# A change to a kernel

A Trainium2 kernel in Tile for eight cores. Each change is traced through the code before it is run; then its result is given, and at the end why.

## The inputs

From the reference program:

~~~python
kernel_name = 'mk_cond_seq_d2_seqx_r4_d69f15'
~~~

The reference program's inputs, by name, type and shape, before any split over the cores:

~~~text
x: bfloat16 [16, 256, 256]
cond_1024: bfloat16 [16, 256]
condB_cfgscale: bfloat16 [16]
L0_cond_norm_in_w: bfloat16 [256]
L0_cond_pre_w: bfloat16 [256, 256]
L0_cond_harm_w: bfloat16 [256, 16]
L0_cond_harm_b: bfloat16 [256]
L0_cond_style_w: bfloat16 [256, 256]
L0_cond_merge_w: bfloat16 [256, 512]
L0_cond_merge_b: bfloat16 [256]
L0_cond_ffn_w1: bfloat16 [1024, 256]
L0_cond_ffn_b1: bfloat16 [1024]
L0_cond_ffn_w2: bfloat16 [256, 1024]
L0_cond_ffn_b2: bfloat16 [256]
L0_cond_norm_out_w: bfloat16 [256]
L1_cond_W_ada: bfloat16 [256, 256]
L1_cond_b_ada: bfloat16 [256]
L1_cond_ln1_g: bfloat16 [256]
L1_cond_ln1_b: bfloat16 [256]
L1_cond_Wqkv: bfloat16 [3072, 256]
L1_cond_qn_g: bfloat16 [64]
L1_cond_qn_b: bfloat16 [64]
L1_cond_kn_g: bfloat16 [64]
L1_cond_kn_b: bfloat16 [64]
L1_cond_Wout: bfloat16 [256, 1024]
L1_cond_mlp_g: bfloat16 [256]
L1_cond_mlp_b: bfloat16 [256]
L1_cond_Wgate: bfloat16 [8, 256]
L1_cond_fc1s: bfloat16 [8, 1024, 256]
L1_cond_b1s: bfloat16 [8, 1024]
L1_cond_fc2s: bfloat16 [8, 256, 1024]
L1_cond_b2s: bfloat16 [8, 256]
~~~

## The kernel

This version passes the check below. Parts that the changes do not touch are left out, as marked.

~~~python
import numpy as np
import ml_dtypes
import concourse.bass as bass
from concourse import mybir
from concourse.libnrt import ArmIdentity, get_fabric
F32 = mybir.dt.float32
F16 = mybir.dt.float16
BF = mybir.dt.bfloat16
AF = mybir.ActivationFunctionType
OP = mybir.AluOpType
AX = mybir.AxisListType
ENG = mybir.EngineType
GROUPS = [list(range(8))]
CORES = ("core_a", "core_b", "hbm")
NPASS = 6
CAP = 96
NPC = 4
LAG = 8
RATE = 1
ND = 1
PACE = (1, 1, 1, 2, 2, 3)
def input_shard_spec():
    return {
        "x": (CORES, None, None),
        "cond_1024": (CORES, None),
        "condB_cfgscale": (CORES,),
        "L1_cond_fc1s": (CORES, None, None),
        "L1_cond_fc2s": (CORES, None, None),
        "L0_cond_ffn_w1": (CORES, None),
        "L0_cond_ffn_w2": (None, CORES),
        "L1_cond_Wout": (None, CORES),
    }
def _bf(a):
    return np.ascontiguousarray(a).astype(ml_dtypes.bfloat16)
def _consts():
    p = np.arange(128)
    ident = np.eye(128, dtype=np.float32)
    cent = np.eye(128, dtype=np.float32) - (p[:, None] // 64 == p[None, :] // 64) / 64.0
    T = 256
# ... lines 40 to 68 left out
    maskr = ((p % 16)[:, None] == np.arange(16)[None, :]).astype(np.float16)
    return _bf(cb1), _bf(cb2), _bf(selT.reshape(16, -1)), np.ascontiguousarray(cf), np.ascontiguousarray(maskr)
def kernel(tc, ins, outs):
    nc = tc.nc
    out = outs[0]
    PE, ACT, DVE, POOL, SP = nc.tensor, nc.scalar, nc.vector, nc.gpsimd, nc.sync
# ... lines 75 to 80 left out
    with tc.sbuf_pool(name="keep", bufs=1) as kp:
        def K(shape, dt, name):
            return kp.tile(shape, dt, name=name)
        CB1 = K([128, cb1_np.shape[1]], BF, "CB1")
        CB2 = K([128, cb2_np.shape[1]], BF, "CB2")
        CF = K([128, cf_np.shape[1]], F32, "CF")
        MR = K([128, 16], F16, "MR")
        b2all = K([8, 256], BF, "b2all")
        EXPO = K([128, 3], F32, "EXPO")
        E6, E5, ONE = EXPO[:, 0:1], EXPO[:, 1:2], EXPO[:, 2:3]
        VB = K([128, 24], F32, "VB")
        B1S = K([128, 64], F32, "B1S")
        tok = K([128, 4, 264], F32, "tok")
        gme = K([128, 8, 4], F32, "gme")
        gmx = K([128, 8, 4], F32, "gmx")
        gm = gme[:].rearrange("p e n -> p n e")
        WALL = K([128, 8, 4096], BF, "WALL")
        tokn = K([128, 4, 256], BF, "tokn")
        IDB, ONES, HST = CB1[:, 0:128], CB1[:, 640:768], CB1[0:16, 768:1024]
        FOLD = CB1[:, 128:640].rearrange("p (k t) -> p k t", k=2)
        CENT, TRI = CB2[:, 0:128], CB2[:, 128:256]
        SEL = CB2[:, 256:416]
        IOTAB = CB2[:, 416 : 416 + CAP]
        IDF, THR0, CPS, STEP = CF[:, 0:128], CF[:, 128:129], CF[:, 129 : 129 + NPASS], CF[:, 129 + NPASS : 129 + 2 * NPASS]
        SLOT = CF[0:CAP, 129 + 2 * NPASS : 130 + 2 * NPASS]
        B1, B2, BADA, LG, LB, MG, MLB = VB[:, 0:8], VB[:, 8:10], VB[:, 10:12], VB[:, 12:14], VB[:, 14:16], VB[:, 16:18], VB[:, 18:20]
        QB = VB[:, 20:21]
        fpool = tc.sbuf_pool(name="fr", bufs=1)
        fp = fpool.__enter__()
        fwork = tc.sbuf_pool(name="fw", bufs=2)
        wk = [fwork.__enter__()]
        front = tc.psum_pool(name="ps", bufs=1)
        ps = front.__enter__()
        share = {
            "aTa": "a", "q0": "a", "aTb": "b", "q1": "b", "LA": "c", "k0": "c", "LB": "d", "k1": "d",
# ... lines 116 to 118 left out
        def T(shape, dt, name):
            return fp.tile(shape, dt, name=name, tag=share.get(name, name))
        def W(shape, dt, tag, bufs=None):
            return wk[0].tile(shape, dt, name=tag, tag=tag, bufs=bufs)
        def A(shape=(128, 512), dt=F32):
            return ps.tile(list(shape), dt, name="A", tag="A", bufs=6)
# ... lines 125 to 135 left out
        SELT = SELTt[:].rearrange("p (t m) -> p t m", t=16)
        xt = T([128, 4, 256], BF, "xt")
        def vec(eng, tile_, row, key, n):
            eng.dma_start(out=tile_[row : row + n, :], in_=ins[key][:].rearrange("(c p) -> c p", p=128))
        def row(eng, dst, key):
            eng.dma_start(out=dst, in_=ins[key][:].rearrange("(o d) -> o d", o=1))
        def load_w(eng, name, key, ot, inn, pat="(t p) i -> p t i"):
            t = T([128, ot, inn], BF, name)
            eng.dma_start(out=t[:], in_=ins[key].rearrange(pat, p=128))
            return t
        TABLE = "natural_log_exp_and_others"
        ACT.preload_act_table_set(TABLE)
# ... lines 148 to 150 left out
        for _ in range(6):
            PE.matmul(pe_up[:], lhsT=sE[:, 0:128], rhs=sE[:], start=True, stop=True)
        for t_ in wrow + [b2row, SELTt]:
            DVE.memset(t_[:], 0.0)
# ... lines 155 to 200 left out
        def evac(dst, src, eng=None, scale=None, bias=None):
# ... lines 202 to 204 left out
            if eng == "v":
# ... lines 206 to 209 left out
                elif scale is None:
                    DVE.tensor_scalar(dst, src, bias, None, OP.add)
                else:
                    DVE.tensor_scalar(dst, src, scale, bias, OP.mult, OP.add)
            else:
                if scale is None and bias is None:
                    ACT.copy(dst, src)
                else:
                    ACT.activation(dst, src, AF.Identity, bias=0.0 if bias is None else bias, scale=1.0 if scale is None else scale)
        def transpose_rows(dst, src, ot, kc, scale=None, rhs=None, t0=0, eng=None):
            step = 8 if rhs is None else 4
            for c in range(kc):
                for g in range(0, ot, step):
                    n = min(step, ot - g)
                    pt = A([128, n, 128], BF if rhs is None else F32)
                    for i in range(n):
                        blk = src[:, t0 + g + i, c * 128 : (c + 1) * 128]
                        if rhs is None:
                            PE.transpose(pt[:, i, :], blk, IDB)
                        else:
                            PE.matmul(pt[:, i, :], lhsT=blk, rhs=rhs, start=True, stop=True)
                    evac(dst[:, c, g * 128 : (g + n) * 128], pt[:].rearrange("p n o -> p (n o)"), eng, scale=None if scale is None else scale(c))
                    yield
        def transpose_cols(dst, src, kc):
            for g in range(0, kc, 4):
                n = min(4, kc - g)
                pt = A([128, n, 256], BF)
                for i in range(n):
                    for o in range(2):
                        PE.transpose(pt[:, i, o * 128 : (o + 1) * 128], src[:, o, (g + i) * 128 : (g + i + 1) * 128], IDB)
                evac(dst[:, g : g + n, 0:256], pt[:])
                yield
        def rsqrt(dst, src, eps_, op=OP.add, tmp=None):
            tmp = dst if tmp is None else tmp
            if op == OP.max:
                DVE.tensor_scalar(tmp, src, eps_, None, op)
                ACT.activation(tmp, tmp, AF.Ln)
            else:
                ACT.activation(tmp, src, AF.Ln, bias=(E6 if eps_ == 1e-6 else E5)[0 : tmp.shape[0], :])
            ACT.activation(dst, tmp, AF.Exp, scale=-0.5)
        DVE.memset(EXPO[:, 0:1], 1e-6)
        DVE.memset(EXPO[:, 1:2], 1e-5)
        DVE.memset(EXPO[:, 2:3], 1.0)
        XR = T([128, 2, 264], BF, "XR")
        WGT = XR[:, :, 256:264]
        DVE.memset(XR[:], 0.0)
        VA = T([128, 10], F32, "VA")
        COND, NIW, HB, NOW = VA[:, 0:4], VA[:, 4:6], VA[:, 6:8], VA[:, 8:10]
# ... lines 258 to 263 left out
        SH1 = T([128, 8, 520], BF, "SH1")
        SH2 = T([128, 8, 1032], BF, "SH2")
        condT = T([128, 2, 2], BF, "condT")
        tgb = T([128, 2, 2], BF, "tgb")
# ... lines 268 to 271 left out
        FS = T([128, 4096], BF, "FS")
        def prep_gate():
            ph = A([16, 256], BF)
            for o in range(2):
                PE.transpose(ph[:, o * 128 : (o + 1) * 128], harm[:, o, :], IDB)
            hwT = T([16, 256], BF, "hwT")
            DVE.tensor_copy(hwT[:], ph[:])
# ... lines 279 to 282 left out
            for c in range(2):
                PE.matmul(pg[:, c, :], lhsT=hwT[:, c * 128 : (c + 1) * 128], rhs=HST, start=True, stop=True)
            yield from transpose_rows(preT, pre_n, 2, 2, scale=lambda c: NIW[:, c : c + 1], eng="v")
            for c in range(2):
# ... lines 287 to 292 left out
        def prep_dir():
            yield from transpose_rows(styT, sty_n, 2, 2, eng="v")
            ptg = A([128, 2, 2], F32)
            for m in range(2):
                for c in range(2):
                    PE.matmul(ptg[:, m, :], lhsT=styT[:, c, m * 128 : (m + 1) * 128], rhs=condT[:, c, :], start=(c == 0), stop=(c == 1))
            DVE.tensor_copy(tgb[:], ptg[:])
            ACT.activation(tsqb[:], ptg[:], AF.Square)
            ACT.activation(sg[:], condT[:], AF.Exp, scale=-1.0)
            prep_xr()
            yield
        def prep_target():
            pts = A([128, 2], F32)
            for c in range(2):
                PE.matmul(pts[:], lhsT=ONES, rhs=tsqb[:, c, :], start=(c == 0), stop=(c == 1))
            rsqrt(rnt[:], pts[:], 1e-24, OP.max, rnt[:])
            DVE.tensor_scalar(cfgh[:], cfgb[:], 2.0, -2.0, OP.min, OP.max)
            DVE.tensor_scalar(cfgh[:], cfgh[:], 0.5, None, OP.mult)
            DVE.tensor_scalar(omc[:], cfgh[:], -1.0, 1.0, OP.mult, OP.add)
            DVE.scalar_tensor_tensor(rnt[:], rnt[:], -1.0, cfgh[:], OP.mult, OP.mult)
            yield
        def prep_row():
            for b in range(2):
                pr = A([1, 256], F32)
                for c in range(2):
                    PE.matmul(pr[:], lhsT=tgb[:, c, b : b + 1], rhs=mrgT[:, 2 + c, :], start=(c == 0), stop=(c == 1))
                ACT.copy(wrow[b][0:1, :], pr[:])
            yield
        def prep_xr():
            pw = A([128, 2, 8], BF)
            for c in range(2):
                PE.transpose(pw[:, c, :], wg_n[:, c * 128 : (c + 1) * 128], IDB[0:8, 0:8])
            for c in range(2):
                DVE.tensor_copy(XR[:, c, c * 128 : (c + 1) * 128], IDB)
            DVE.tensor_copy(XR[:, :, 256:264], pw[:])
        def prep_share():
            p1 = A([128, 4, 128], BF)
            for c in range(2):
                PE.transpose(p1[:, c, :], w1p[:, c * 128 : (c + 1) * 128], IDB)
            for o in range(2):
                PE.transpose(p1[:, 2 + o, :], w2p[:, o, :], IDB)
            for c in range(2):
                ACT.activation(OWN1[:, c * 128 : (c + 1) * 128], p1[:, c, :], AF.Copy, scale=NOW[:, c : c + 1])
            ACT.copy(OWN1[:, 256:512], p1[:, 2:4, :].rearrange("p n o -> p (n o)"))
            pg = A([128, 8], F32)
            for c in range(2):
# ... lines 339 to 341 left out
        def prep_share2():
            pq = A([128, 4, 128], F32)
            for i in range(2):
                for c in range(2):
                    PE.matmul(pq[:, 2 * i + c, :], lhsT=qkvp[:, i, c * 128 : (c + 1) * 128], rhs=CENT, start=True, stop=True)
            evac(OWN2[:, 0:512], pq[:].rearrange("p n o -> p (n o)"), "s")
            p2 = A([128, 4, 128], BF)
            for c in range(2):
                PE.transpose(p2[:, c, :], qkvp[:, 2, c * 128 : (c + 1) * 128], IDB)
            for o in range(2):
                PE.transpose(p2[:, 2 + o, :], wop[:, o, :], IDB)
            ACT.copy(OWN2[:, 512:1024], p2[:].rearrange("p n o -> p (n o)"))
            po = A([128, 8], F32)
            for c in range(2):
                PE.matmul(po[:], lhsT=wop[:, c, :], rhs=WGT[:, c, :], start=(c == 0), stop=(c == 1))
            DVE.tensor_copy(OWN2[:, 1024:1032], po[:])
            with tc.collective(replica_groups=GROUPS, shared_outs=[SH1[:], SH2[:]], sems=2) as cc:
                i0 = cc.remote_dma_broadcast_einops(SH1[:], OWN1[:], remote_sem=cc.sems[0], repeat="R p f -> S p R f")
                i1 = cc.remote_dma_broadcast_einops(SH2[:], OWN2[:], remote_sem=cc.sems[1], repeat="R p f -> S p R f")
                cc.wait_inc(cc.sems[0], i0, acquire=[SH1[:]])
                cc.wait_inc(cc.sems[1], i1, acquire=[SH2[:]])
            yield
        def prep_ffn():
            pvb = A([128, 22], BF)
            PE.transpose(pvb[:], vpb[:], IDB[0:22, 0:22])
            DVE.tensor_copy(VB[:, 0:22], pvb[:])
            b2c = T([128, 2], BF, "b2c")
            DVE.tensor_copy(b2c[:], B2)
            pb2 = A([1, 8], F32)
            for c in range(2):
                PE.matmul(pb2[:], lhsT=b2c[:, c : c + 1], rhs=WGT[:, c, :], start=(c == 0), stop=(c == 1))
            DVE.tensor_copy(b2row[0:1, 256:264], pb2[:])
            yield
        def prep_shift():
            DVE.tensor_scalar(sg[:], sg[:], 1.0, None, OP.add)
            DVE.reciprocal(sg[:], sg[:])
            sil = T([128, 2, 2], BF, "sil")
# ... lines 379 to 385 left out
            lbb = T([128, 2], F32, "lbb")
            DVE.tensor_tensor(lbb[:], LB, BADA, OP.add)
            for m in range(2):
                DVE.tensor_scalar(sh[:, m, :], psh[:, m, :], lbb[:, m : m + 1], None, OP.add)
            yield
        def prep_gains():
            v_ = SELTt[0:16, 0:1024].rearrange("p (a d) -> p a d", d=64)
            for i in range(2):
                DVE.tensor_tensor(v_, v_, gains[:, i : i + 1, :].broadcast_to([16, 16, 64]), OP.mult)
            DVE.tensor_scalar(VB[:, 22:23], QB, VB[:, 21:22], 0.125, OP.mult, OP.mult)
            yield
        def prep_out():
            pvc = A([128, 64], BF)
            PE.transpose(pvc[:], vpc[:], IDB[0:64, 0:64])
            DVE.tensor_copy(B1S[:], pvc[:])
            yield
        def prep_fs(q):
            pt = A([128, 8, 128], BF)
            for i in range(8):
                if q < 2:
                    PE.transpose(pt[:, i, :], f1_n[:, i, q * 128 : (q + 1) * 128], IDB)
                else:
                    PE.transpose(pt[:, i, :], f2_n[:, i % 2, ((q - 2) * 4 + i // 2) * 128 : ((q - 2) * 4 + i // 2 + 1) * 128], IDB)
            yield
            DVE.tensor_copy(FS[:, q * 1024 : (q + 1) * 1024], pt[:].rearrange("p n o -> p (n o)"))
            yield
        def prep_expert():
            with tc.collective(replica_groups=GROUPS, shared_outs=[WALL[:]], sems=1) as cc:
                i0 = cc.remote_dma_broadcast_einops(WALL[:], FS[:], remote_sem=cc.sems[0], repeat="R p f -> S p R f")
                cc.wait_inc(cc.sems[0], i0, acquire=[WALL[:]])
        def background():
            pv = A([128, 10], BF)
            PE.transpose(pv[:], vpa[:], IDB[0:10, 0:10])
            DVE.tensor_copy(VA[:], pv[:])
            DVE.tensor_copy(condT[:].rearrange("p c b -> p b c"), COND.rearrange("p (b c) -> p b c", b=2))
# ... lines 421 to 450 left out
        def fill(n):
            for _ in range(n):
                done.add(next(bg, "end"))
        def need(name):
            while name not in done:
                fill(1)
        QA, QBB, QC, QD = (T([128, 2, 2, 512], BF, n) for n in ("LA", "LB", "LC", "LD"))
# ... lines 458 to 461 left out
        HB_ = (slice(0, 256), slice(256, 512))
        def lead():
# ... lines 464 to 474 left out
            for c in range(2):
                for j in range(4):
                    PE.transpose(px[:, c, j * 128 : (j + 1) * 128], xt[:, j, c * 128 : (c + 1) * 128], IDB)
            evac(xT[:], px[:], "v")
            for b in range(2):
# ... lines 480 to 483 left out
                evac(fT[:, :, HB_[b]], pf[:], "v" if b else "s")
                if not b:
                    fill(1)
            need("gate")
# ... lines 488 to 504 left out
            sc = W([128, 512], F32, "sc", 1)
            oms = W([128, 512], BF, "oms", 1)
            for b in range(2):
                DVE.tensor_scalar(rg[:, HB_[b]], pqs[:, HB_[b]], 1e-24, None, OP.max)
# ... lines 509 to 515 left out
            for b in range(2):
                h = HB_[b]
                DVE.scalar_tensor_tensor(sc[:, h], pd[:, h], rnt[:, b : b + 1], rg[:, h], OP.mult, OP.mult)
                DVE.tensor_scalar(oms[:, h], sc[:, h], omc[:, b : b + 1], None, OP.add)
                DVE.tensor_tensor(u[:, :, h], gT[:, :, h], oms[:, h].rearrange("p (o t) -> p o t", o=1).broadcast_to([128, 2, 256]), OP.mult)
            need("target")
            for b in range(2):
                DVE.tensor_scalar(sE[0:1, HB_[b]], sc[0:1, HB_[b]], -1.0, cfgh[0:1, b : b + 1], OP.mult, OP.add)
            for m in range(2):
                for c in range(2):
# ... lines 526 to 532 left out
            for m in range(2):
                PE.matmul(pr[:], lhsT=ONES, rhs=ysq[:, m, :], start=(m == 0), stop=(m == 1))
            ry = W([128, 512], BF, "oms", 1)
            ryf = W([128, 512], F32, "rg", 1)
            for b in range(2):
# ... lines 538 to 556 left out
        ZR = T([128, 2, 8, 2, 2, 1], F32, "ZR")
        redo = {}
        late = []
        def chain(b):
            x1, st, mv = (T([128, 2, w], F32, f"{n}{b}") for n, w in (("x1", 264), ("st", 6), ("mv", 2)))
            r1 = T([128, 2], F32, f"r1{b}")
            hn = T([128, 2, 256], BF, f"hn{b}")
            for n in range(2):
                pn = A([128, 264], F32)
                tt = slice(b * 256 + n * 128, b * 256 + (n + 1) * 128)
                PE.matmul(pn[:], lhsT=ONES, rhs=b2row[:], start=True, stop=False)
                for c in range(2):
                    PE.matmul(pn[:], lhsT=xT[:, c, tt], rhs=XR[:, c, :], start=False, stop=False)
# ... lines 570 to 574 left out
                DVE.bn_aggr(mv[:, n, :], st[:, n, :])
                evac(x1[:, n, :], pn[:], "s")
            rsqrt(r1[:], mv[:, :, 1], 1e-5)
            for n in range(2):
                DVE.tensor_scalar(hn[:, n, :], x1[:, n, 0:256], mv[:, n, 0:1], r1[:, n : n + 1], OP.subtract, OP.mult)
            yield 1
            hT = T([128, 2, 256], BF, f"hT{b}")
            phn = A([128, 2, 256], BF)
            for c in range(2):
                for n in range(2):
                    PE.transpose(phn[:, c, n * 128 : (n + 1) * 128], hn[:, n, c * 128 : (c + 1) * 128], IDB)
            for c in range(2):
                evac(hT[:, c, :], phn[:, c, :], "v", scale=LG[:, c : c + 1], bias=sh[:, c, b : b + 1])
            yield 1
            qh = T([128, 8, 256], BF, f"q{b}")
            kh = T([128, 8, 256], BF, f"k{b}")
            def qk(tp):
                return (qh if tp < 4 else kh)[:, 2 * (tp % 4) : 2 * (tp % 4) + 2, :]
            pvar = [None, None]
            sqs = []
            rB = [T([128, 256], BF, f"rB{i}{b}") for i in range(2)]
            def variance(tp):
                j = tp // 4
                if tp % 4 == 0:
                    pvar[j] = ps.tile([128, 256], F32, name="V", tag="V", bufs=2)
                for i in range(2):
                    t = 2 * (tp % 4) + i
                    PE.matmul(pvar[j][:], lhsT=SEL[:, 30 - 2 * t : 158 - 2 * t], rhs=sqs[tp][:, i, :], start=(t == 0), stop=(t == 7))
                if tp % 4 == 3:
                    rBf = W([128, 256], F32, "rBf", 1)
                    rsqrt(rB[j][:], pvar[j][:], 1e-5, tmp=rBf[:])
            def scale_pair(tp):
                pb = A([128, 2, 256])
                for i in range(2):
                    PE.matmul(pb[:, i, :], lhsT=SELT[:, 2 * tp + i, :], rhs=rB[tp // 4][:], start=True, stop=True)
                v_ = qk(tp)
                DVE.tensor_tensor(v_, pb[:], v_, OP.mult)
                if tp < 4:
                    DVE.tensor_scalar(v_, v_, VB[:, 22:23], None, OP.add)
            for tp in range(8):
                wo_ = 0 if tp < 4 else 256
                pq = A([128, 2, 256])
                for i in range(2):
                    m = (tp % 4) * 2 + i
                    for c in range(2):
                        PE.matmul(pq[:, i, :], lhsT=SH2[:, m, wo_ + c * 128 : wo_ + (c + 1) * 128], rhs=hT[:, c, :], start=(c == 0), stop=(c == 1))
                evac(qk(tp), pq[:], "s")
                sq = W([128, 2, 256], BF, "sq", 4)
# ... lines 623 to 631 left out
            variance(6)
            vS = T([128, 2, 16, 66], BF, f"vS{b}")
            POOL.memset(vS[:, :, :, 64:66], 1.0)
            for n in range(2):
                for hf in range(2):
                    pvv = A([128, 8, 64], F32)
                    for c in range(2):
                        PE.matmul(pvv[:].rearrange("p (r h) d -> p r (h d)", r=4), lhsT=hT[:, c, n * 128 : (n + 1) * 128], rhs=SH2[:, 4 * hf : 4 * hf + 4, 512 + c * 128 : 640 + c * 128], start=(c == 0), stop=(c == 1))
                    evac(vS[:, n, hf * 8 : (hf + 1) * 8, 0:64], pvv[:])
                    if not n:
                        if not hf:
                            variance(7)
                        else:
                            scale_pair(1)
                    else:
                        if not hf:
                            scale_pair(4)
                        else:
                            scale_pair(5)
                    yield 1
            oS = T([128, 2, 1024], BF, f"oS{b}")
            Ps = {}
            oT = T([128, 8, 256], BF, f"oT{b}")
            pw_ = []
            def flip_oT(t0):
                pt = A([128, 2, 256], BF)
                for t in range(2):
                    for n in range(2):
                        PE.transpose(pt[:, t, n * 128 : (n + 1) * 128], oS[:, n, (t0 + t) * 128 : (t0 + t + 1) * 128], IDB)
                evac(oT[:, t0 : t0 + 2, :], pt[:], "v" if t0 % 4 else "s")
            def project(t0):
                for n in range(2):
                    if t0 == 0:
                        pw_.append(A([128, 264], F32) if b else ps.tile([128, 264], F32, name="V", tag="V", bufs=2))
                    for t in range(t0, t0 + 2):
                        PE.matmul(pw_[n][:], lhsT=oT[:, t, n * 128 : (n + 1) * 128], rhs=SH2[:, t, 768:1032], start=(t == 0), stop=(t == 7))
            def attend(t):
                s = [A([128, 2, 256]) for _ in range(2)]
                for mt in range(2):
                    for hh in range(2):
                        PE.matmul(
                            s[hh][:, mt, :],
                            lhsT=kh[hh * 64 : hh * 64 + 64, t, mt * 128 : (mt + 1) * 128],
                            rhs=qh[hh * 64 : hh * 64 + 64, t, :],
                            start=True, stop=True,
                        )
                P = W([128, 2, 2, 256], BF, "P", 5)
                for hh in range(2):
                    ACT.activation(P[:, hh], s[hh][:], AF.Exp)
                Ps[t] = P
            def weigh(t):
                P = Ps[t]
                po = A([128, 2, 2, 66], F32)
                for nt in range(2):
                    for hh in range(2):
                        for mt in range(2):
                            PE.matmul(
                                po[:, nt, hh, :],
                                lhsT=P[:, hh, mt, nt * 128 : (nt + 1) * 128],
                                rhs=vS[:, mt, 2 * t + hh, :],
                                start=(mt == 0), stop=(mt == 1),
                            )
                rz = ZR[:, b, t]
                DVE.reciprocal(rz, po[:, :, :, 64:65])
                for nt in range(2):
                    DVE.tensor_tensor(
                        oS[:, nt, t * 128 : (t + 1) * 128].rearrange("p (h d) -> p h d", h=2),
                        po[:, nt, :, 0:64], rz[:, nt].broadcast_to([128, 2, 64]), OP.mult)
            for t in range(8):
                attend(t)
                if t < 2:
                    scale_pair(t + 2)
                    scale_pair(t + 6)
                yield 1
                if t:
                    weigh(t - 1)
                    yield 1
            for t0 in (0, 2, 4):
                flip_oT(t0)
            weigh(7)
            if b:
                zin = W([128, 64], F32, "sc", 1)
                zc = T([128, 1], BF, "zc")
                zv = ZR[:].rearrange("p b t n h o -> p (b t n h o)")
                DVE.tensor_scalar(zin[:], zv, 1e-20, None, OP.is_ge)
                DVE.scalar_tensor_tensor(zin[:], zv, 1e20, zin[:], OP.is_le, OP.mult, accum_out=zc[:])
            yield 1
            def residual():
                for n in range(2):
                    DVE.tensor_tensor(tok[:, 2 * b + n, 256:264], pw_[n][:, 256:264], x1[:, n, 256:264], OP.add)
                if b:
                    late[:] = [(pw_[n], x1) for n in range(2)]
                    return
                for n in range(2):
                    DVE.tensor_tensor(tok[:, n, 0:256], pw_[n][:, 0:256], x1[:, n, 0:256], OP.add)
                token_stats(0)
                token_stats(1)
            project(0)
            project(2)
            flip_oT(6)
            if b:
                pzc = A([1, 1])
                PE.matmul(pzc[:], lhsT=zc[:], rhs=ONES[:, 0:1], start=True, stop=True)
                DVE.tensor_copy(zint[:], pzc[:])
            project(4)
            project(6)
            residual()
            def exact():
                for h in range(16):
                    t, r = h // 2, slice(h % 2 * 64, h % 2 * 64 + 64)
                    for n in range(2):
                        s = A([128, 256])
                        PE.matmul(s[:], lhsT=qh[r, t, n * 128 : (n + 1) * 128], rhs=kh[r, t, :], start=True, stop=True)
                        m = W([128, 1], F32, "xm")
                        DVE.tensor_reduce(m[:], s[:], AX.X, OP.max)
                        DVE.tensor_scalar(m[:], m[:], -1.0, None, OP.mult)
                        P = W([128, 256], BF, "jk")
                        ACT.activation(P[:], s[:], AF.Exp, bias=m[:])
                        pt = A([128, 2, 128], BF)
                        for i in range(2):
                            PE.transpose(pt[:, i, :], P[:, i * 128 : (i + 1) * 128], IDB)
                        PT = W([128, 2, 128], BF, "oms", 1)
                        ACT.copy(PT[:], pt[:])
                        po = A([128, 66])
                        for i in range(2):
                            PE.matmul(po[:], lhsT=PT[:, i, :], rhs=vS[:, i, h, :], start=(i == 0), stop=(i == 1))
                        rz = W([128, 1], F32, "xz")
                        DVE.reciprocal(rz[:], po[:, 64:65])
                        DVE.tensor_scalar(oS[:, n, h * 64 : h * 64 + 64], po[:, 0:64], rz[:], None, OP.mult)
                for t0 in (0, 2, 4, 6):
                    flip_oT(t0)
                pw_.clear()
                for t0 in (0, 2, 4, 6):
                    project(t0)
                residual()
            redo[b] = exact
            yield 1
        def gating():
            def rest(n):
                DVE.tensor_tensor(tok[:, 2 + n, 0:256], late[n][0][:, 0:256], late[n][1][:, n, 0:256], OP.add)
            L = tok[:, :, 256:264]
            token_scale(0)
            token_norm(0, POOL, 0, 1)
            mx = W([128, 4, 1], F32, "mx", 1)
            DVE.tensor_reduce(mx[:], L, AX.X, OP.max)
            ge = W([128, 4, 8], F32, "ge", 1)
            DVE.tensor_tensor(ge[:], L, mx[:].broadcast_to([128, 4, 8]), OP.subtract)
            ACT.activation(ge[:], ge[:], AF.Exp)
            gs = W([128, 4, 1], F32, "gs", 1)
            rest(0)
            DVE.tensor_reduce(gs[:], ge[:], AX.X, OP.add)
            DVE.reciprocal(gs[:], gs[:])
            DVE.tensor_tensor(gm, ge[:], gs[:].broadcast_to([128, 4, 8]), OP.mult)
            POOL.tensor_copy(gmx[:], gme[:])
            rest(1)
            token_stats(2)
            token_stats(3)
            token_norm(0, DVE, 1, 2)
        zint = K([1, 1], mybir.dt.int32, "zint")
        tst = K([128, 4, 6], F32, "tst")
        tmv = K([128, 4, 2], F32, "tmv")
        trs = K([128, 4], F32, "trs")
        def token_stats(n):
            DVE.bn_stats(tst[:, n, :], tok[:, n, 0:256])
            DVE.bn_aggr(tmv[:, n, :], tst[:, n, :])
        def token_scale(b):
            tb = slice(2 * b, 2 * b + 2)
            rsqrt(trs[:, tb], tmv[:, tb, 1], 1e-5)
        def token_norm(b, eng=DVE, lo=0, hi=2):
            for n in range(2 * b + lo, 2 * b + hi):
                eng.tensor_scalar(tokn[:, n, :], tok[:, n, 0:256], tmv[:, n, 0:1], trs[:, n : n + 1], OP.subtract, OP.mult)
        order = tc.manual_schedule(engines={ENG.PE, ENG.Activation, ENG.DVE})
        order.__enter__()
        lead()
        c0, c1 = chain(0), chain(1)
        ahead = behind = 0
        live0 = live1 = True
        next(c0)
        next(c1)
        next(c0)
        next(c1)
        while live0 or live1:
            if live0:
                u = next(c0, "end")
                live0 = u != "end"
                ahead += u == 1
                fill(RATE)
            if (ahead >= LAG or not live0) and live1:
                live1 = next(c1, "end") != "end"
                ahead -= 1
                behind += 1
                fill(RATE)
        need("expert")
        order.__exit__(None, None, None)
        good = nc.values_load(zint[:], min_val=0, max_val=8192)
        with tc.If(good > 8191, preferred_fallthrough_block=True) as cmp:
            with tc.manual_schedule(engines={ENG.PE, ENG.Activation, ENG.DVE}):
                gating()
        with cmp.Else():
            for b in range(2):
                redo[b]()
            gating()
        order = tc.manual_schedule(engines={ENG.PE, ENG.Activation, ENG.DVE})
        order.__enter__()
        token_scale(1)
        front.__exit__(None, None, None)
        fwork.__exit__(None, None, None)
        fpool.__exit__(None, None, None)
        with (
            tc.sbuf_pool(name="bk", bufs=1, reuse_waits="tile") as bp,
            tc.sbuf_pool(name="bw", bufs=2, reuse_waits="tile") as bw,
            tc.psum_pool(name="pt", bufs=1, reuse_waits="tile") as pq2,
        ):
            wk[0] = bw
            def Q(shape, dt=F32):
                return pq2.tile(list(shape), dt, name="Q", tag="Q", bufs=3)
            def T(shape, dt, name):
                return bp.tile(shape, dt, name=name)
            VT = T([128, 8, 4], F32, "VT")
            VR = T([128, 4, 8, 16], F32, "VR")
            THR = T([128, 8], F32, "THR")
            every = T([128, 8, 4, 256], BF, "every")
            wal = [WALL[:, e] for e in range(8)]
            with tc.collective(replica_groups=GROUPS, shared_outs=[VT[:], THR[:], every[:]], sems=2 + NPC) as cc:
                i0 = cc.remote_dma_broadcast_einops(VT[:], gmx[:], remote_sem=cc.sems[0], rearrange="R P S F -> S P R F")
                def bank(i, shape=(128, 2, 256)):
                    return pq2.tile(list(shape), F32, name=f"acc{i}", tag=f"acc{i}", bufs=1)
                y0 = bank(0)
                V16 = bank(1, (128, 512))
                tokT = T([128, 2, 512], BF, "tokT")
                yd = [[(y0, 0), (y0, 1)]]
                def H():
                    return pq2.tile([128, 512], F32, name="H", tag="H", bufs=3)
                def token_flip(b):
                    pt = Q([128, 2, 256], BF)
                    for c in range(2):
                        for n in range(2):
                            PE.transpose(pt[:, c, n * 128 : (n + 1) * 128], tokn[:, 2 * b + n, c * 128 : (c + 1) * 128], IDB)
                    for c in range(2):
                        evac(tokT[:, c, HB_[b]], pt[:, c, :], "s", scale=MG[:, c : c + 1], bias=MLB[:, c : c + 1])
                def hidden(e, g, b, m0, nm):
                    ph_ = H()
                    for i in range(nm):
                        for c in range(2):
                            PE.matmul(ph_[:, i * 256 : (i + 1) * 256], lhsT=wal[e][:, c * 1024 + (m0 + i) * 128 : c * 1024 + (m0 + i + 1) * 128], rhs=tokT[:, c, HB_[b]], start=(c == 0), stop=(c == 1))
                    for i in range(nm):
                        ACT.activation(g[:, m0 + i, HB_[b]], ph_[:, i * 256 : (i + 1) * 256], AF.Gelu_apprx_tanh, bias=B1S[:, e * 8 + m0 + i : e * 8 + m0 + i + 1])
                def outer(e, g, n, k):
                    t_, i_ = yd[e][n]
                    PE.matmul(t_[:, i_, :], lhsT=g[:, k, n * 128 : (n + 1) * 128], rhs=wal[e][:, 2048 + k * 256 : 2048 + (k + 1) * 256], start=(k == 0), stop=(k == 7))
                def dense():
                    g = T([128, 8, 512], BF, "gd")
                    for m in range(0, 8, 2):
                        hidden(0, g, 0, m, 2)
                        yield
                    for m in range(0, 8, 2):
                        hidden(0, g, 1, m, 2)
                        yield
                        for k in range(4):
                            outer(0, g, m // 4, (m % 4) * 2 + k)
                        yield
                    y1 = pq2.tile([128, 2, 256], F32, name="H", tag="H", bufs=3)
                    yd[0] += [(y1, 0), (y1, 1)]
                    for n in (2, 3):
                        for k in range(8):
                            outer(0, g, n, k)
                            if k % 4 == 3:
                                yield
                dn = dense()
                def pace(n):
                    for _ in range(n):
                        next(dn, None)
                base = T([128, NPASS + 1], F32, "base")
                part = T([128, NPASS + 1], F32, "part")
                thr = T([128, 1], F32, "thr")
                DVE.tensor_copy(base[:, 0:1], THR0)
                DVE.memset(part[:, 0:1], 0.0)
                ACT.preload_act_table_set("gelu_apprx_tanh_and_others")
                token_flip(0)
                cc.wait_inc(cc.sems[0], i0, acquire=[VT[:]])
                for n in range(4):
                    DVE.tensor_copy(VR[:, n], VT[:, :, n : n + 1].broadcast_to([128, 8, 16]))
                    PE.transpose(V16[:, n * 128 : (n + 1) * 128], VR[:, n].rearrange("p r c -> p (r c)"), IDF)
                token_norm(1)
                token_flip(1)
                for k in range(NPASS):
# ... lines 918 to 921 left out
                    pc = Q([128, 16])
                    PE.matmul(pc[:], lhsT=cnt[:].broadcast_to([128, 128]), rhs=MR[:], start=True, stop=True)
                    jn = W([128, 16], F32, "jn")
                    DVE.scalar_tensor_tensor(base[:, k + 1 : k + 2], base[:, k : k + 1], part[:, k : k + 1], CPS[:, k : k + 1], OP.add, OP.add)
                    DVE.scalar_tensor_tensor(jn[:], pc[:], 512.0, STEP[:, k : k + 1].broadcast_to([128, 16]), OP.is_ge, OP.mult, accum_out=part[:, k + 1 : k + 2])
                DVE.tensor_tensor(thr[:], base[:, NPASS : NPASS + 1], part[:, NPASS : NPASS + 1], OP.add)
                i1 = cc.remote_dma_broadcast_einops(THR[:], thr[:], remote_sem=cc.sems[1], repeat="R p f -> S p (R f)")
                cc.wait_inc(cc.sems[1], i1, acquire=[THR[:]])
# ... lines 930 to 935 left out
                ppos = Q([128, 4, 8])
                PE.matmul(ppos[:], lhsT=TRI, rhs=mskb[:], start=True, stop=False)
                for n in range(1, 4):
                    PE.matmul(ppos[:, n:4], lhsT=ONES, rhs=mskb[:, 0 : 4 - n], start=False, stop=(n == 3))
# ... lines 940 to 947 left out
                def stage_s(e, pos=pos):
                    S = W([128, 4, CAP], BF, "S1", 4)
                    DVE.tensor_tensor(S[:], IOTAB.rearrange("p (o s) -> p o s", o=1).broadcast_to([128, 4, CAP]), pos[:, :, e : e + 1].broadcast_to([128, 4, CAP]), OP.is_equal)
                    Ss[e] = S
                def stage_t(e):
                    ST = W([CAP, 512], BF, "ST", 4)
                    DVE.tensor_scalar(ST[:], posB[:, e], SLOT, None, OP.is_equal)
                    STs[e] = ST
                def stage_a(e, pos=pos, flip=False):
                    if e not in Ss:
                        stage_s(e, pos)
                    S = Ss[e]
# ... lines 960 to 964 left out
                    for c in range(2):
                        DVE.tensor_scalar(xs[:, c, :], px_[:, c, :], MG[:, c : c + 1], MLB[:, c : c + 1], OP.mult, OP.add)
                    xsT[e] = xs
                    if not flip:
                        return
                    pst = Q([CAP, 4, 128], BF)
                    for n in range(4):
                        PE.transpose(pst[:, n, :], S[:, n, :], IDB)
                    ST = W([CAP, 512], BF, "ST", 4)
                    ACT.copy(ST[:], pst[:].rearrange("p n t -> p (n t)"))
                    STs[e] = ST
                def stage_b(e):
                    g = W([128, 8, CAP], BF, "hg", 2)
                    for hf in range(2):
                        ph_ = pq2.tile([128, 4, CAP], F32, name="H", tag="H", bufs=3)
                        for i in range(4):
                            m = hf * 4 + i
                            for c in range(2):
                                PE.matmul(ph_[:, i, :], lhsT=wal[e][:, c * 1024 + m * 128 : c * 1024 + (m + 1) * 128], rhs=xsT[e][:, c, :], start=(c == 0), stop=(c == 1))
                        hb = W([128, 4, CAP], F32, "hb", 2)
                        DVE.tensor_tensor(hb[:], ph_[:], B1S[:, e * 8 + hf * 4 : e * 8 + hf * 4 + 4].rearrange("p (m o) -> p m o", o=1).broadcast_to([128, 4, CAP]), OP.add)
                        ACT.activation(g[:, hf * 4 : hf * 4 + 4, :], hb[:], AF.Gelu_apprx_tanh)
                    hg[e] = g
                def stage_c(e):
                    py_ = Q([CAP, 257])
                    for k in range(8):
                        PE.matmul(py_[:, 0:256], lhsT=hg[e][:, k, :], rhs=wal[e][:, 2048 + k * 256 : 2048 + (k + 1) * 256], start=(k == 0), stop=(k == 7))
                    for n in range(4):
                        PE.matmul(py_[:, 256:257], lhsT=Ss[e][:, n, :], rhs=gmb[:, n, e : e + 1], start=(n == 0), stop=(n == 3))
                    wsl = W([CAP, 1], F32, "wsl", 2)
                    DVE.tensor_copy(wsl[:], py_[:, 256:257])
                    Y = W([CAP, 256], BF, "Y", 2)
                    evac(Y[:], py_[:, 0:256], "v" if e % 2 else "s", scale=wsl[:])
                    return Y
                def stage_d(e, Y, window=0):
                    if window:
                        for i in range(2):
                            pm = Q([128, 2, 256])
                            for n in range(2):
                                PE.matmul(pm[:, n, :], lhsT=STs[e][:, (2 * i + n) * 128 : (2 * i + n + 1) * 128], rhs=Y[:], start=True, stop=True)
                            DVE.tensor_tensor(tok[:, 2 * i : 2 * i + 2, 0:256], tok[:, 2 * i : 2 * i + 2, 0:256], pm[:], OP.add)
                        return
                    for n in range(4):
                        PE.matmul(acc[n // 2][:, n % 2, :], lhsT=STs[e][:, n * 128 : (n + 1) * 128], rhs=Y[:], start=False, stop=(e == 7 and n % 2 == 1))
                def every_token(lo, hi):
                    for e in range(ND):
                        for n in range(lo, hi):
                            t_, i_ = yd[e][n]
                            yb = W([128, 256], BF, "yb", 4)
                            ACT.activation(yb[:], t_[:, i_, :], AF.Identity, scale=gmm[:, n, e : e + 1])
                            POOL.tensor_tensor(tok[:, n, 0:256], tok[:, n, 0:256], yb[:], OP.add)
                ppT = Q([8, 4, 128], BF)
                for n in range(4):
                    PE.transpose(ppT[:, n, :], pos[:, n, :], IDB)
                posT = T([8, 4, 128], BF, "posT")
                ACT.copy(posT[:], ppT[:])
                posB = T([CAP, 8, 512], BF, "posB")
                posD = tc.dram_tile([8, 512], BF, name="posD")
# ... lines 1023 to 1030 left out
                for n in range(4):
                    PE.transpose(pgm[:, n, :], gmb[:, n, :], IDB)
                gmT = T([8, 4, 128], BF, "gmT")
                ACT.copy(gmT[:], pgm[:])
                every_token(0, 2)
                pace(1)
# ... lines 1037 to 1040 left out
                Y = None
# ... lines 1042 to 1071 left out
                def window(w):
                    posw = W([128, 4, 8], BF, "posw")
                    DVE.tensor_scalar(posw[:], posf[:], -1.0 * CAP * w, None, OP.add)
                    for e in range(ND, 8):
                        stage_s(e, posw)
                        stage_a(e, flip=True)
                        stage_b(e)
                        stage_d(e, stage_c(e), w)
                FO = T([128, 4, 256], BF, "FO")
                def total():
                    for n in range(4):
                        DVE.tensor_tensor(FO[:, n, :], acc[n // 2][:, n % 2, :], tok[:, n, 0:256], OP.add)
                with tc.If(crowd > CAP, preferred_fallthrough_block=False) as cmp:
                    window(1)
                    with tc.If(crowd > 2 * CAP):
                        for w in range(2, 6):
                            window(w)
                    total()
                with cmp.Else():
                    total()
                per = 4 // NPC
# ... lines 1093 to 1119 left out
~~~

## The check

Each version is built for the chip and then run in the instruction-level simulator with its race detector on. The run must end, and the outputs must be finite and agree with the reference within bounds. A version can fail by a data race, a semaphore race, a deadlock, NaN or inf, wrong values, a read of memory that it has not written, or a refusal by the build. The simulator fills memory that was never written with NaN and refuses most reads of bytes that still belong to an earlier tile. Tile gives a tile its slot at its first write; tiles of one tag take their slots in the order in which the code first writes them, while other ready work may be reordered; a deadlock over slots is found when the kernel is built.

## Change 1, to the kernel above

~~~diff
--- before.py
+++ after.py
@@ -736,12 +736,17 @@
             project(4)
             project(6)
             residual()
-            def exact():
-                for h in range(16):
-                    t, r = h // 2, slice(h % 2 * 64, h % 2 * 64 + 64)
+            vH = vS[:].rearrange("p i (t h) d -> p i t h d", h=2)
+            def exact(t):
+                kx = W([128, 256], BF, "xk", 1)
+                qx = W([128, 256], BF, "xq", 1)
+                DVE.tensor_copy(kx[:], kh[:, t, :])
+                DVE.tensor_copy(qx[:], qh[:, t, :])
+                for h in range(2):
+                    r = slice(h * 64, h * 64 + 64)
                     for n in range(2):
                         s = A([128, 256])
-                        PE.matmul(s[:], lhsT=qh[r, t, n * 128 : (n + 1) * 128], rhs=kh[r, t, :], start=True, stop=True)
+                        PE.matmul(s[:], lhsT=qx[r, n * 128 : (n + 1) * 128], rhs=kx[r, :], start=True, stop=True)
                         m = W([128, 1], F32, "xm")
                         DVE.tensor_reduce(m[:], s[:], AX.X, OP.max)
                         DVE.tensor_scalar(m[:], m[:], -1.0, None, OP.mult)
@@ -754,20 +759,31 @@
                         ACT.copy(PT[:], pt[:])
                         po = A([128, 66])
                         for i in range(2):
-                            PE.matmul(po[:], lhsT=PT[:, i, :], rhs=vS[:, i, h, :], start=(i == 0), stop=(i == 1))
+                            PE.matmul(po[:], lhsT=PT[:, i, :], rhs=vH[:, i, t, h, :], start=(i == 0), stop=(i == 1))
                         rz = W([128, 1], F32, "xz")
                         DVE.reciprocal(rz[:], po[:, 64:65])
-                        DVE.tensor_scalar(oS[:, n, h * 64 : h * 64 + 64], po[:, 0:64], rz[:], None, OP.mult)
-                for t0 in (0, 2, 4, 6):
-                    flip_oT(t0)
-                pw_.clear()
-                for t0 in (0, 2, 4, 6):
-                    project(t0)
-                residual()
-            redo[b] = exact
+                        DVE.tensor_scalar(oX[:, n, h * 64 : h * 64 + 64], po[:, 0:64], rz[:], None, OP.mult)
+                pt = A([128, 2, 128], BF)
+                for n in range(2):
+                    PE.transpose(pt[:, n, :], oX[:, n, :], IDB)
+                PT = W([128, 2, 128], BF, "oms", 1)
+                ACT.copy(PT[:], pt[:])
+                for n in range(2):
+                    pw = A([128, 264], F32)
+                    PE.matmul(pw[:], lhsT=PT[:, n, :], rhs=SH2[:, t, 768:1032], start=True, stop=True)
+                    DVE.tensor_tensor(x1[:, n, :], x1[:, n, :], pw[:], OP.add)
+            oX = T([128, 2, 128], BF, f"oX{b}")
+            def settle():
+                DVE.tensor_copy(tok[:, 2 * b : 2 * b + 2, :], x1[:])
+                if not b:
+                    token_stats(0)
+                    token_stats(1)
+            redo[b] = exact, settle
             yield 1
         def gating():
             def rest(n):
+                if not late:
+                    return
                 DVE.tensor_tensor(tok[:, 2 + n, 0:256], late[n][0][:, 0:256], late[n][1][:, n, 0:256], OP.add)
             L = tok[:, :, 256:264]
             token_scale(0)
@@ -828,8 +844,12 @@
             with tc.manual_schedule(engines={ENG.PE, ENG.Activation, ENG.DVE}):
                 gating()
         with cmp.Else():
+            with tc.For_i(0, 8, 1) as t:
+                for b in range(2):
+                    redo[b][0](t)
+            late.clear()
             for b in range(2):
-                redo[b]()
+                redo[b][1]()
             gating()
         order = tc.manual_schedule(engines={ENG.PE, ENG.Activation, ENG.DVE})
         order.__enter__()
~~~

### Trace

1. The diff, in its order.
 - `exact()` becomes `exact(t)`. The static loop over 16 heads becomes two heads of a pair `t`, with a view `vH` of `vS` and new `fw` tiles under tags "xk" and "xq" ([128,256] BF, one slot each).
 - The score matmul reads `qx[r, ...]` and `kx[r, :]` in place of `qh[r, t, ...]` and `kh[r, t, :]`.
 - The value matmul reads `vH[:, i, t, h, :]`. The normalised result goes to `oX` ([128,2,128] BF, pool `fr`, tag `oX{b}`) in place of `oS`.
 - The flips, `pw_.clear()`, `project` and `residual()` go out of the redo. A transpose to a tag "A" bank, a copy to tag "oms", two matmuls against `SH2[:, t, 768:1032]` and an add into `x1` come in.
 - `settle()` is new: `x1` to `tok`, and the statistics for b=0. `redo[b]` becomes a pair.
 - `rest(n)` returns when `late` is empty.
 - The Else gets `tc.For_i(0, 8, 1)` around `redo[b][0](t)`, then `late.clear()`, then `redo[b][1]()`.

2. Names at call time. `exact` uses `oX`, which is bound below it. The call comes only in the Else, after both generators have run to their end, so the binding exists. `T` is rebound later to the `bk` pool, but `oX = T(...)` runs inside `chain` before that rebinding. `as t` binds a name in `kernel`; `attend`, `weigh`, `variance`, `flip_oT` and `load_w` have their own `t`. Closed.

3. Does clearing `late` break the If branch? The order of tracing is: chain(1) runs `late[:] = [(pw_[n], x1) ...]`, giving two entries; the If body traces `gating()` with `rest(0)` and `rest(1)` emitting their adds; only then does the Else run `late.clear()` and trace its own `gating()`. There `rest` emits nothing. The instructions of the If branch are therefore those of the version before.

4. Indices of the loop, by hand. `vS` is [128,2,16,66]; `(t h)` with h=2 gives t=8, and element (t,h) is head 2t+h. Trip t=0 reads heads 0 and 1, t=3 reads 6 and 7, t=7 reads 14 and 15. The last start inside a row block is 15*66 = 990, and 990+66 = 1056 = 16*66, so it stays in bounds. `kh[:, t, :]` reaches 7*256+256 = 2048, its row. `SH2[:, 7, 768:1032]` ends at 8*1032, its row. The old form took `t = h // 2` and partitions `h % 2 * 64`; the new `r = slice(h*64, h*64+64)` for h in 0,1 is the same pairing. In bounds.

5. Are the operands with a loop index legal? The register-held offsets stand in the free dimension: `kh[:, t, :]` and `qh[:, t, :]` as DVE sources, `vH[:, i, t, h, :]` and `SH2[:, t, 768:1032]` as moving operands. Every stationary operand has a static address, and partition starts 0 and 64 are static. The offsets step 132 and 1032 bf16 elements, so they are multiples of the element size, which the Trainium skill's SBUF page requires. The page names no rule against a moving operand at a register offset. Whether the builder accepts one is not shown in the printed code, so some risk of a refusal stays here.

6. Are the matmuls right? `qx[r, n*128:...]` is [64,128] and `kx[r,:]` is [64,256], both on the same 64 partitions; the output `s` is [128,256] fp32, 1 KiB of a bank. `po` is [128,66] with a group of two. `pw` is [128,264] fp32, 1056 bytes, one bank, start and stop both True. Each group has its own A tile, so no zero region is shared by two open groups. The new transpose writes bf16 pairs of even length into a [128,2,128] BF tile, also one bank.

7. Who writes `oX` before `PE.transpose(pt[:, n, :], oX[:, n, :], IDB)`? For h=0,1 and n=0,1, `oX[:, n, h*64 : h*64+64]` covers [0,128) of both n. All four writes precede the transposes in the trace, and Tile tracks that read after write. On the next trip `oX` is rewritten after the back edge, a full barrier by default. No unwritten byte is read.

8. Does the sum agree? Before, `tok = pw_ + x1` over 264 columns, with `pw_` the sum over t of `oT[:, t].T @ SH2[:, t, 768:1032]`. Now `PT[:, n, :]` is the transposed 128-column pair block, and `x1[:, n, :] += pw` for each t in fp32. Eight trips, t=0..7, each once, add the same eight terms in another rounding order. `x1` is 264 wide, as is `pw`. `settle` copies both n blocks, logits included, to `tok[:, 2b:2b+2, :]`.
 Could the first attempt be counted twice? `residual()` before the branch writes `tok`, never `x1`; `x1` still holds the pre-attention rows plus the bias row. So it is not counted twice.

9. Statistics in the Else. For b=0 `settle` calls `token_stats(0)` and `(1)` before `gating()` reads `tmv[:, 0:2, 1]`. For b=1 `gating()` itself calls `token_stats(2)` and `(3)` after `rest(1)`, and `tok[:, 2:4]` was filled by `settle`. `L` is read after both copies. Closed.

10. PSUM slots. Tag "A" has 6. The two `pw_` tiles of b=1 may still hold slots, since the If branch reads them; four remain. One (b, h, n) round needs `s`, then `pt`, then `po`, each consumed by DVE or ACT with no later A tile needed first. The tail needs `pt`, `pw`, `pw`. With "oms" at one slot, each `PT` is read by matmuls that depend only on A slots freed by earlier consumers. `kx` and `qx` at one slot: b=1's copy waits for b=0's score matmuls, which do not depend on b=1. No cycle appears. The old Else also needed two new A tiles for `project`, and that need is gone.

11. Lifetimes. `x1`, `qh`, `kh`, `vS` and `SH2` were already read in the Else by the old `exact` and `residual`, so no shared tag is held longer. SBUF growth is 2*512 bytes for "xk" and "xq" plus 2*512 for `oX0` and `oX1`: 2 KiB. The total cannot be formed from the printed lines.

12. Order on engines. `DVE.tensor_tensor(x1[:, n, :], x1[:, n, :], pw[:], OP.add)` has one PSUM and one SBUF input, which the PSUM page allows. GpSimd touches none of the new tiles. The loop stands outside `manual_schedule`; its dependencies and semaphores are Tile's, and the back edge drains all engines before resetting them. `WALL` and its remote semaphore are not touched in the loop.

13. Weighing. No certain fault was met. The branch taken when `good > 8191` is unchanged, and the redo computes the same sums. The riskiest new access is `rhs=SH2[:, t, 768:1032]` (with `vH[:, i, t, h, :]`): its bounds close by `For_i(0, 8, 1)` against the eight blocks of `SH2`. What stays open is the builder's acceptance of a register offset there, and of a tile first written in a loop inside an Else. The forecast is a pass, with a build refusal as the likeliest alternative.

Verdict before the run: it passes the check (chance of passing: 75 in 100).

### Result

The version deadlocked.

~~~text
concourse.bass_interp.DeadlockException: Deadlock detected!
Tile A_1447 (needed by I-1431, BassTileLoopBlock from kernel.py::847) is waiting for a slot of tag 'A' (without tag= or offset=, a tile's tag is its name) of pool 'ps' (bufs=6); only 2 of that tag's slots are held (by A_1362, A_1365), but this control-flow block can't start until as many are free as its body uses.
If the tiles on a line above must be live at the same time, raise bufs= for their tag or give some of them another tag.
Core 0 deadlocked waiting for tile slot A_1447 (space=PSUM, bytes=262144, tag=Some("A_ps_117")) in instruction I-1431
Core 0, ins I-1617, InstTensorCopy from kernel.py::777 deadlocked waiting for instruction I-1529, InstTensorTensor from kernel.py::774 to complete in instruction I-1617
Core 0, ins I-1617, InstTensorCopy from kernel.py::777 deadlocked waiting for instruction I-1526, InstTensorTensor from kernel.py::774 to complete in instruction I-1617
Core 0, ins I-1618, InstBNStats from kernel.py::811 deadlocked waiting for instruction I-1617, InstTensorCopy from kernel.py::777 to complete in instruction I-1618
Core 0, ins I-1619, InstBNStatsAggregate from kernel.py::812 deadlocked waiting for instruction I-1618, InstBNStats from kernel.py::811 to complete in instruction I-1619
Core 0, ins I-1620, InstBNStats from kernel.py::811 deadlocked waiting for instruction I-1617, InstTensorCopy from kernel.py::777 to complete in instruction I-1620
Core 0, ins I-1621, InstBNStatsAggregate from kernel.py::812 deadlocked waiting for instruction I-1620, InstBNStats from kernel.py::811 to complete in instruction I-1621
Core 0, ins I-1623, InstActivation from kernel.py::248 deadlocked waiting for instruction I-1621, InstBNStatsAggregate from kernel.py::812
~~~

## Trying a fix

The message says the loop block I-1431 (line 847) needs A_1447, while A_1362 and A_1365 hold two of tag "A"'s six slots; it starts only with as many free as its body uses. Those two are by the code chain(1)'s `pw_` tiles: `late` carries them into the If arm's `rest(n)`, so they outlive `project`. The body creates 2*(4*3+3)=30 "A" tiles, so it likely rotates through all six; four are free. `with tc.For_i(0, 8, 1) as t:` turned slot-by-slot waiting into one demand. The waits at 777 (`settle`), 811, 812 and 248 follow from it; the last line is cut. A repair must take the loop's PSUM off "A". Tag "V" has two banks, whose variance and chain(0) `pw_` users end before the branch, so the fast arm stays unchanged.

~~~diff
--- before.py
+++ after.py
@@ -739,4 +739,6 @@
             vH = vS[:].rearrange("p i (t h) d -> p i t h d", h=2)
             def exact(t):
+                def VX(shape, dt=F32):
+                    return ps.tile(shape, dt, name="V", tag="V", bufs=2)
                 kx = W([128, 256], BF, "xk", 1)
                 qx = W([128, 256], BF, "xq", 1)
@@ -746,5 +748,5 @@
                     r = slice(h * 64, h * 64 + 64)
                     for n in range(2):
-                        s = A([128, 256])
+                        s = VX([128, 256])
                         PE.matmul(s[:], lhsT=qx[r, n * 128 : (n + 1) * 128], rhs=kx[r, :], start=True, stop=True)
                         m = W([128, 1], F32, "xm")
@@ -753,10 +755,10 @@
                         P = W([128, 256], BF, "jk")
                         ACT.activation(P[:], s[:], AF.Exp, bias=m[:])
-                        pt = A([128, 2, 128], BF)
+                        pt = VX([128, 2, 128], BF)
                         for i in range(2):
                             PE.transpose(pt[:, i, :], P[:, i * 128 : (i + 1) * 128], IDB)
                         PT = W([128, 2, 128], BF, "oms", 1)
                         ACT.copy(PT[:], pt[:])
-                        po = A([128, 66])
+                        po = VX([128, 66])
                         for i in range(2):
                             PE.matmul(po[:], lhsT=PT[:, i, :], rhs=vH[:, i, t, h, :], start=(i == 0), stop=(i == 1))
@@ -764,5 +766,5 @@
                         DVE.reciprocal(rz[:], po[:, 64:65])
                         DVE.tensor_scalar(oX[:, n, h * 64 : h * 64 + 64], po[:, 0:64], rz[:], None, OP.mult)
-                pt = A([128, 2, 128], BF)
+                pt = VX([128, 2, 128], BF)
                 for n in range(2):
                     PE.transpose(pt[:, n, :], oX[:, n, :], IDB)
@@ -770,5 +772,5 @@
                 ACT.copy(PT[:], pt[:])
                 for n in range(2):
-                    pw = A([128, 264], F32)
+                    pw = VX([128, 264], F32)
                     PE.matmul(pw[:], lhsT=PT[:, n, :], rhs=SH2[:, t, 768:1032], start=True, stop=True)
                     DVE.tensor_tensor(x1[:, n, :], x1[:, n, :], pw[:], OP.add)
~~~

The loop body then asks for no "A" slot and for at most two of "V", both free by then. Two suffice: `s` is read into `P` before `po` needs its slot, `pt` is copied before the next `s`, and each `pw` is added before a later tile. The bank total stays 6+2=8. Open risks are a register offset in the matmul operands, `oX` first written inside the loop, and left-out users of the tags. A pass is likelier than not. Chance of passing: 80 in 100.

The patched version passed the check.

The run confirms that with the loop's five `A(...)` calls on "V" the build and the check go through; the patched version was not run on a chip. The patch cures the fault for the check and takes nothing back from the change. It leaves two banks for the redo, where four slots of "A" were free. The try's "A repair must take the loop's PSUM off "A"" was too strong: by the code, adding `pw_` to `x1` in `chain(1)` before the branch would end the two held tiles instead, at the price of changing the fast arm. That repair was not run. That the body wanted all six "A" slots stays unproven, since the failing run shows only that four were too few.

## Why change 1 failed

The rule that decides the case stands in the build's message: this control-flow block, the loop, starts only when as many slots of the tag are free as its body uses. The old redo was unrolled inside the Else, with no loop block around it, and it passed with the same two `pw_` tiles kept for the If arm. That its tiles took the four free slots in turn is inferred from this; no message shows it. The two held tiles hurt only once `tc.For_i` claimed slots for the whole body.

On a chip. The build stops while the instructions are being ordered, so no program exists and nothing reaches a chip.

The trace in hindsight. Step 10 went wrong. It found the right facts, "The two `pw_` tiles of b=1 may still hold slots" and "four remain", then asked only whether one (b, h, n) round and the tail could run in four. It assumed that slots are handed out tile by tile inside the loop. Its remark that the old need for new `project` tiles is gone pointed the wrong way: the loop block asked for more at one time.

The loop, its `A(...)` calls, `bufs=6` and the list `late` were all printed. `late.clear()` only empties a Python list and frees no slot.

The doubts of step 13 about a register offset and about a tile first written in a loop inside an Else were unfounded: the patched version keeps `vH[:, i, t, h, :]`, `SH2[:, t, 768:1032]` and `oX`. Step 5 also left out the 256-element step of `kh` and `qh`.

To carry over. When code moves into the body of a control-flow block, such as a `tc.For_i`, compare the slots that the whole body uses of each tag with those still held by tiles alive across the block, including tiles kept only for the other arm of the branch.
